# A change to a kernel

A Trainium2 kernel in raw Bass. Each change is traced through the code before it is run; then its result is given, and at the end why.

## The inputs

From the reference program:

~~~python
kernel_name = 'mk_seq_preln_d1_jaxref_r4_6bef95'
~~~

The reference program's inputs, by name, type and shape:

~~~text
L0_attn_x: float32 [16, 512, 256]
L0_attn_Wq: float32 [256, 256]
L0_attn_bq: float32 [256]
L0_attn_Wk: float32 [256, 256]
L0_attn_bk: float32 [256]
L0_attn_Wv: float32 [256, 256]
L0_attn_bv: float32 [256]
L0_attn_Wo: float32 [256, 256]
L0_attn_bo: float32 [256]
L0_attn_J_attn: float32 [16, 16, 16]
L0_attn_lambda_attn: float32 []
L0_ffn_ln_scale: float32 [256]
L0_ffn_ln_bias: float32 [256]
L0_ffn_gate_w: float32 [8, 256]
L0_ffn_Wg: float32 [8, 256, 512]
L0_ffn_Wu: float32 [8, 256, 512]
L0_ffn_Wd: float32 [8, 512, 256]
L0_ffn_sWg: float32 [256, 512]
L0_ffn_sWu: float32 [256, 512]
L0_ffn_sWd: float32 [512, 256]
~~~

## The kernel

This version passes the check below. Parts that the changes do not touch are left out, as marked.

~~~python
import concourse.bass as bass
from concourse import mybir
from contextlib import ExitStack
F32 = mybir.dt.float32
F32R = mybir.dt.float32r
BF16 = mybir.dt.bfloat16
I32 = mybir.dt.int32
ALU = mybir.AluOpType
ACT = mybir.ActivationFunctionType
AX = mybir.AxisListType
P = 128
NB, S, D = 16, 512, 256
H, HD = 16, 16
KT = D // P
TT = S // P
NT = NB * TT
HG = 4
G = H // HG
PG = P // HD
NE, INTER = 8, 512
IT = INTER // P
EPS = 1e-5
MASK = -1e30
NSLOT = 2 * NT + NE - 1
ZR = 3
# ... lines 26 to 28 left out
MROW = STACK
LOADS = 16 * 12
PROLOGUE, TAIL = -1, NB
SHARED_FIRST = 9
class Batch:
    def __init__(self, i, off):
        self.i, self.off = i, off
        self.v = off if isinstance(i, int) and i == 0 else i * 2 + off
        self.par = off % 2
        self.fixed = isinstance(i, int)
    def plus(self, k):
        return Batch(self.i, self.off + k)
    def half(self):
        return self.off // 2 if self.fixed else self.i + self.off // 2
    def at_least(self, n):
        return (not self.fixed) or self.off >= n
    def at_most(self, n):
        return (not self.fixed) or self.off <= n
# ... lines 47 to 76 left out
    for at, (step, pl, kind, j, rel) in enumerate(PIECES):
# ... lines 78 to 90 left out
def build(nc, x, wqT, bq, wkT, bk, wvT, bv, woT, bo, J, lam, lns, lnb, gwT, Wg, Wu, Wd, sWg, sWu, sWd, out):
# ... lines 92 to 94 left out
    x1_d = nc.dram_tensor("x1_d", [NB, P, TT, D], F32, kind="Internal").ap()
    ys_d = nc.dram_tensor("ys_d", [NT, P, D], F32, kind="Internal").ap()
# ... lines 97 to 99 left out
    with top:
        def sbt(ctx, name, shape, dt=F32):
            return ctx.enter_context(nc.sbuf_tensor(name, shape, dt))
# ... lines 103 to 106 left out
        xs_zeroed = top.enter_context(nc.semaphore("xs_zeroed"))
# ... lines 108 to 110 left out
        with ExitStack() as c:
            moe_stages(nc, c, sbt, lns, lnb, gwT, Wg, Wu, Wd, sWg, sWu, sWd, out,
                       x1_d, ys_d, xs_d, yo_d, ident, ones, mv2, eps)
def attention_stage(nc, ctx, sbt, x_v, wqT, bq, wkT, bk, wvT, bv, woT, bo, J, lam,
                    k_parts, q_parts, x1_d, xs_d, ident, ones, mv2, eps, xs_zeroed):
    def sb(name, shape, dt=F32):
        return sbt(ctx, name, shape, dt)
    def sem(name):
        return ctx.enter_context(nc.semaphore(name))
    wq = sb("wq", [P, KT, D])
    wk = sb("wk", [P, KT, D])
    wv = sb("wv", [P, KT, D])
    wo = sb("wo", [P, KT, D])
    bq_c = sb("bq_c", [P, 2])
    bk_c = sb("bk_c", [P, 2])
    bv_b = sb("bv_b", [P, D])
    bo_b = sb("bo_b", [P, D])
    lam_b = sb("lam_b", [P, 1])
    jb = sb("jb", [P, 2, P])
    ident_bf = sb("ident_bf", [P, P], BF16)
    mask_bf = sb("mask_bf", [P, P], BF16)
    mv1 = sb("mv1", [P, NT, 2])
    rstd1 = sb("rstd1", [P, NT])
    st1 = sb("st1", [P, 2, TT, 6])
    zrows = sb("zrows", [P, ZR * D])
    pace_v = sb("pace_v", [1, 1])
    with ExitStack() as c1:
        mvt = sbt(c1, "mvt", [P, 2, TT, 2])
        xs1 = sbt(c1, "xs1", [P, 4, TT, D])
        s_w = c1.enter_context(nc.semaphore("s_w"))
        s_j = c1.enter_context(nc.semaphore("s_j"))
        s_x = [c1.enter_context(nc.semaphore(f"s_x{r}")) for r in range(4)]
        s_jz = c1.enter_context(nc.semaphore("s_jz"))
        s_id0 = c1.enter_context(nc.semaphore("s_id0"))
        s_id = c1.enter_context(nc.semaphore("s_id"))
        s_st = c1.enter_context(nc.semaphore("s_st"))
        s_ag = c1.enter_context(nc.semaphore("s_ag"))
        s_cp = c1.enter_context(nc.semaphore("s_cp"))
        s_ep = c1.enter_context(nc.semaphore("s_ep"))
        s_sq = c1.enter_context(nc.semaphore("s_sq"))
        block = c1.enter_context(nc.Block())
        @block.sync
        def _(sp):
            for r in range(4):
                sp.dma_start(xs1[:, r], x_v[r]).then_inc(s_x[r], 16)
            with sp.Fori(1, NB // 4) as i:
                for r in range(4):
                    sp.wait_ge(s_st, (i - 1) * 16 + 4 * r + 4)
                    sp.nop(nofuse=True)
                    sp.dma_start(xs1[:, r], x_v[bass.ds(i * 4 + r, 1)].rearrange("o p t d -> (o p) t d")).then_inc(s_x[r], 16)
            sp.wait_ge(s_w, 16 * 11)
            sp.nop(nofuse=True)
            sp.wait_ge(s_j, 16 * H)
            sp.nop(nofuse=True)
        @block.scalar
        def _(act):
            for t, src in ((wq, wqT), (wk, wkT), (wv, wvT), (wo, woT)):
                act.dma_start(t[:], src.rearrange("(k p) n -> p k n", p=P)).then_inc(s_w, 16)
            for g in range(2):
                for t, src in ((bq_c, bq), (bk_c, bk)):
                    act.dma_start(t[:, g:g + 1], src[g * P:(g + 1) * P].rearrange("(p o) -> p o", o=1)).then_inc(s_w, 16)
            act.dma_start(bv_b[:], bv.rearrange("(o n) -> o n", o=1).to_broadcast([P, D])).then_inc(s_w, 16)
            act.dma_start(bo_b[:], bo.rearrange("(o n) -> o n", o=1).to_broadcast([P, D])).then_inc(s_w, 16)
            act.dma_start(lam_b[:], lam.rearrange("(o n) -> o n", o=1).to_broadcast([P, 1])).then_inc(s_w, 16)
            act.wait_ge(s_jz, 1)
            for h in range(H):
                r = (h % PG) * HD
                act.dma_start(jb[r:r + HD, h // PG, r:r + HD], J[h]).then_inc(s_j, 16)
            act.wait_ge(s_ep, 1)
            act.wait_ge(s_cp, NB)
            nc.scalar.activation(rstd1[:], mv1[:, :, 1], ACT.Sqrt, bias=eps[:, 0:1]).then_inc(s_sq, 1)
        @block.gpsimd
        def _(pool):
            nc.gpsimd.memset(jb[:], 0.0).then_inc(s_jz, 1)
            nc.gpsimd.memset(zrows[:], 0.0)
            nc.gpsimd.memset(ident[:], 0.0).then_inc(s_id0, 1)
            nc.gpsimd.memset(ident_bf[:], 0.0).then_inc(s_id0, 1)
            nc.gpsimd.memset(mask_bf[:], 0.0).then_inc(s_id0, 1)
            nc.gpsimd.memset(ones[:], 1.0).then_inc(s_id0, 1)
            pool.wait_ge(s_id0, 4)
            for t in (ident, ident_bf):
                nc.gpsimd.affine_select(out=t[:], in_=t[:], compare_op=ALU.not_equal, fill=1.0, base=0,
                                        pattern=[[-1, P]], channel_multiplier=1).then_inc(s_id, 1)
            nc.gpsimd.affine_select(out=mask_bf[:], in_=mask_bf[:], compare_op=ALU.is_ge, fill=MASK, base=0,
                                    pattern=[[-1, P]], channel_multiplier=1).then_inc(s_id, 1)
            pool.wait_ge(s_w, 16 * 11)
            pool.wait_ge(s_j, 16 * H)
            nc.gpsimd.tensor_scalar(jb[:], jb[:], lam_b[:, 0:1], None, ALU.mult).then_inc(s_id, 1)
        @block.vector
        def _(dve):
            nc.vector.memset(eps[:], EPS).then_inc(s_ep, 1)
            def stats(i, r, first):
                dve.wait_ge(s_x[r], i * 16 + 16 if not first else 16)
# ... lines 204 to 242 left out
    ps_rows = [ctx.enter_context(nc.psum_tensor(f"ps_rows{r}", [P, S], F32)) for r in range(2)]
    ps_cols = [ctx.enter_context(nc.psum_tensor(f"ps_cols{r}", [P, 2, S], F32)) for r in range(2)]
    ps_o = ctx.enter_context(nc.psum_tensor("ps_o", [P, S], F32))
    ps_m = ctx.enter_context(nc.psum_tensor("ps_m", [P, S], F32))
# ... lines 247 to 283 left out
    def _(pe):
        def piece(b, n, place):
            for kind, j, d, before in pieces_at(b, n, place):
                if before:
                    pe.wait_ge(taken[before[0]], count(*before))
                if kind == "xt":
                    pe.wait_ge(xn_ready, d.v + 1)
                    for t in range(TT):
                        mm = nc.tensor.transpose(ps_m[:, t * P:(t + 1) * P], xn[:, t, j * P:(j + 1) * P], ident[:])
                elif kind in ("k", "q"):
                    pe.wait_ge(taken["xt"], count("xt", 1, d))
                    w = wk if kind == "k" else wq
                    for k in range(KT):
                        mm = nc.tensor.matmul(ps_m[:], w[:, k, j * P:(j + 1) * P], xT[:, k], start=k == 0, stop=k == KT - 1)
                elif kind == "qj":
                    pe.wait_ge(kth_done, d.v * 4 + 3 + j)
                    mm = nc.tensor.matmul(ps_m[:], jb[:, j], th[:, j], start=True, stop=True)
                elif kind == "v":
                    for tt in range(2):
                        t = 2 * j + tt
                        for k in range(KT):
                            mm = nc.tensor.matmul(ps_m[:, tt * D:(tt + 1) * D], xT[:, k, t * P:(t + 1) * P], wv[:, k],
                                                  start=k == 0, stop=k == KT - 1)
                elif kind == "mt":
                    pe.wait_ge(nm_ready, d.v * G + j + 1)
                    for t in range(TT):
                        mm = nc.tensor.transpose(ps_m[:, t * P:(t + 1) * P], nm[:, t].bitcast(F32), ident[:])
                elif kind == "ot":
                    pe.wait_ge(o_taken, d.v * G + j + 1)
                    for t in range(TT):
                        mm = nc.tensor.transpose(ps_m[:, t * P:(t + 1) * P], osb[:, t * P:(t + 1) * P], ident[:])
                elif kind == "ont":
                    pe.wait_ge(taken["ot"], count("ot", G - 1, d))
                    for t in range(TT):
                        mm = nc.tensor.transpose(ps_m[:, t * P:(t + 1) * P], on[:, d.par, t, j * P:(j + 1) * P], ident[:])
                elif kind == "out":
                    pe.wait_ge(taken["ont"], count("ont", 1, d))
                    for tt in range(2):
                        t = 2 * j + tt
                        for k in range(KT):
                            mm = nc.tensor.matmul(ps_m[:, tt * D:(tt + 1) * D], onT[:, k, t * P:(t + 1) * P], wo[:, k],
                                                  start=k == 0, stop=k == KT - 1)
                mm.then_inc(ready[kind], 1)
        def rows(b, n, h):
# ... lines 328 to 339 left out
            bank = ps_rows[h % 2]
# ... lines 341 to 344 left out
        def cols(b, n, pair):
# ... lines 346 to 350 left out
            for e in range(2):
                hh = slot(b, g) + 2 * pair + e
                mm = nc.tensor.matmul(ps_cols[pair][:, e, jt * P:S], ks[0:MROW + 2, hh, jt * P:(jt + 1) * P],
                                      qs[0:MROW + 2, hh, jt * P:S], start=True, stop=True)
            mm.then_inc(cols_ready, 1)
        def pv(b, n):
# ... lines 357 to 362 left out
            for h in range(HG):
                mm = nc.tensor.matmul(ps_o[2 * HD * h:2 * HD * (h + 1), jt * P:S], vt[:, b.par, jt, g * HG + h],
# ... lines 365 to 450 left out
    def _(dve):
# ... lines 452 to 517 left out
        def statistics(d, t):
# ... lines 519 to 521 left out
            if t == TT - 1:
# ... lines 523 to 528 left out
                at = d.v * TT
# ... lines 530 to 585 left out
    def _(sp):
# ... lines 587 to 643 left out
        def batch(b):
            for n in range(STEPS):
# ... lines 646 to 668 left out
                if n in (9, 10, 11) and b.at_least(0) and b.at_most(NB - 2):
                    at = b.v * ZR + n - 9
# ... lines 671 to 686 left out
def moe_stages(nc, ctx, sbt, lns, lnb, gwT, Wg, Wu, Wd, sWg, sWu, sWd, out,
               x1_d, ys_d, xs_d, yo_d, ident, ones, mv2, eps):
    pos = sbt(ctx, "pos", [P, NT, 2], I32)
    wgt = [sbt(ctx, f"wgt{r}", [P, NT]) for r in range(2)]
    slot_e = sbt(ctx, "slot_e", [1, NSLOT], I32)
    rstd2 = sbt(ctx, "rstd2", [P, NT])
    shared_weights = (sWg, sWu, sWd)
    with ExitStack() as c:
        xall = sbt(c, "xall", [P, NT, D])
# ... lines 696 to 710 left out
def gate_stage(nc, ctx, sbt, lns, lnb, gwT, x1_d, ident, mv2, eps, rstd2, rr, logits, gws, gwb):
    def sb(name, shape, dt=F32):
        return sbt(ctx, name, shape, dt)
    def sem(name):
        return ctx.enter_context(nc.semaphore(name))
    RING = 4
# ... lines 717 to 722 left out
    ps_t = [ctx.enter_context(nc.psum_tensor(f"ps_gt{r}", [P, S], F32)) for r in range(4)]
    ps_l = [ctx.enter_context(nc.psum_tensor(f"ps_gl{r}", [P, TT, NE], F32)) for r in range(2)]
    w_loaded = sem("wg_loaded")
# ... lines 726 to 742 left out
        for t, src in ((gw, gwT),):
# ... lines 744 to 756 left out
    def _(pe):
        def step(i, r):
# ... lines 759 to 761 left out
            for k in range(KT):
                bank = KT * (r % 2) + k
                if later or r >= 2:
                    pe.wait_ge(turned_taken, (b - 2) * KT + k + 1)
                for t in range(TT):
                    mm = nc.tensor.transpose(ps_t[bank][:, t * P:(t + 1) * P], x1[:, r, t, k * P:(k + 1) * P], ident[:])
                mm.then_inc(turned, 1)
            if later or r >= 1:
                products(b - 1, (r - 1) % 2, later or r >= 3)
        def products(b, par, later):
# ... lines 772 to 774 left out
            for t in range(TT):
                for k in range(KT):
                    mm = nc.tensor.matmul(ps_l[par][:, t], xT[:, par, k, t * P:(t + 1) * P], gws[:, k],
                                          start=k == 0, stop=k == KT - 1)
            mm.then_inc(lg_ready, 1)
# ... lines 780 to 783 left out
    def _(act):
        nc.scalar.activation(rstd2[:], mv2[:, :, 1], ACT.Sqrt, bias=eps[:, 0:1]).then_inc(root, 1)
        def step(i, r):
            b = i * RING + r
            for k in range(KT):
                act.wait_ge(turned, b * KT + k + 1)
                if not isinstance(i, int) or r >= 2:
                    act.wait_ge(lg_ready, b - 1)
                nc.scalar.activation(xT[:, r % 2, k], ps_t[KT * (r % 2) + k][:], ACT.Copy).then_inc(turned_taken, 1)
# ... lines 793 to 796 left out
    def _(dve):
        dve.wait_ge(w_loaded, 16 * 5)
        for k in range(KT):
            nc.vector.tensor_scalar(gwb[:, k], gw[:, k], bi[:, k:k + 1], None, ALU.mult)
            nc.vector.tensor_scalar(gws[:, k], gw[:, k], sc[:, k:k + 1], None, ALU.mult).then_inc(gw_ready, 1)
        dve.wait_ge(root, 1)
        nc.vector.reciprocal(rstd2[:], rstd2[:]).then_inc(rs_ready, 1)
        dve.wait_ge(rs_ready, 1)
        nc.vector.tensor_tensor(v3[:], mv2[:, :, 1], rstd2[:], ALU.mult).then_inc(rs_ready, 1)
        dve.wait_ge(rs_ready, 2)
        nc.vector.tensor_tensor(v3[:], v3[:], rstd2[:], ALU.mult).then_inc(rs_ready, 1)
        def step(i, r):
            b = i * RING + r
            dve.wait_ge(lg_ready, b + 1)
            o = logits[:, b * TT:(b + 1) * TT] if isinstance(i, int) else logits[:, bass.ds(b * TT, TT)]
            nc.vector.tensor_copy(o, ps_l[r % 2][:]).then_inc(lg_taken, 1)
        over_fours(dve, step)
        dve.wait_ge(root, 2)
# ... lines 815 to 820 stand in the diff
            return sbt(ctx, name + tag, shape, dt)
        def sem(name):
# ... lines 823 to 850 stand in the diff
    def has(self, s):
        return s.at_least(0) and s.at_most(self.count - 1)
# ... lines 853 to 860 stand in the diff
        if s.at_least(2):
            eng.wait_ge(self.y_taken, (s.v - 1) * 2)
            eng.nop(nofuse=True)
        eng.dma_start(self.x1[:, s.par], self.batch_of(self.x1_d, s)).then_inc(self.x1_loaded[s.par], 16)
    def store(self, eng, s):
        if not self.has(s):
            return
        ys_v = self.ys_d.rearrange("(c t) p d -> c p t d", t=TT)
        for j in range(2):
# ... lines 870 to 875 stand in the diff
        nc = self.nc
# ... lines 877 to 909 stand in the diff
            self.gate_up(pe, s, 0)
        if self.has(s.plus(-1)):
            self.down(pe, s.plus(-1))
        if self.has(s):
            for i in range(1, IT):
                self.gate_up(pe, s, i)
                if i == 2:
                    self.transposes(pe, s.plus(1))
    def copies(self, act, s):
        if not self.has(s):
            return
        for k in range(KT):
# ... lines 922 to 928 stand in the diff
        for i in range(IT):
            act.wait_ge(self.g_ready, s.v * IT + i + 1)
# ... lines 931 to 938 stand in the diff
        dve.wait_ge(self.x1_loaded[s.par], (s.half() + 1) * 16)
        if s.at_least(2):
            dve.wait_ge(self.xt_ready, (s.v - 1) * KT)
        for t in range(TT):
            at = (s.v + self.base) * TT + t
            if s.fixed:
                m, rs = self.mv2[:, at, 0:1], self.rstd2[:, at:at + 1]
            else:
                m, rs = self.mv2[:, bass.ds(at, 1), 0], self.rstd2[:, bass.ds(at, 1)]
            a = self.nc.vector.tensor_scalar(self.x2[:, s.par, t], self.x1[:, s.par, t], m, rs, ALU.subtract, ALU.mult)
        a.then_inc(self.x2_ready, 1)
# ... lines 950 to 957 stand in the diff
            if s.at_least(1):
                dve.wait_ge(self.y_stored[j], s.v * 16)
            self.nc.vector.tensor_tensor(self.ysb[:, j], self.ps_y[j][:], self.x1[:, s.par, 2 * j:2 * j + 2], ALU.add)\
                .then_inc(self.y_taken, 1)
# ... lines 962 to 969 stand in the diff
    step(Batch(0, 0))
    step(Batch(0, 1))
    with eng.Fori(0, pairs) as i:
        step(Batch(i, 2))
        step(Batch(i, 3))
    for s in range(2 + 2 * pairs, 2 + 2 * pairs + tail):
        step(Batch(0, s))
def route_stage(nc, ctx, sbt, x1_d, xall, ones, mv2, rr, logits, gws, gwb, pos, wgt, slot_e):
    def sb(name, shape, dt=F32):
        return sbt(ctx, name, shape, dt)
    def sem(name):
        return ctx.enter_context(nc.semaphore(name))
    lower = sb("lower", [P, P])
    sgb = sb("sgb", [P, 2, NE])
    a = sb("ra", [P, NT, NE])
    b = sb("rb", [P, NT, NE])
    prob = sb("prob", [P, NT, NE])
    oh = [sb(f"oh{r}", [P, NT, NE]) for r in range(2)]
    rank = sb("rank", [P, NT, NE])
    m1 = sb("m1", [P, NT])
    m2 = sb("m2", [P, NT])
    cc = sb("cc", [P, NT])
    desc = sb("desc", [P, NE])
    one64 = sb("one64", [P, NT])
# ... lines 994 to 1000 left out
    ps_s = ctx.enter_context(nc.psum_tensor("ps_s", [P, 2, NE], F32))
# ... lines 1002 to 1016 left out
    def _(pe):
        for c, w in enumerate((gws, gwb)):
            for k in range(KT):
                mm = nc.tensor.matmul(ps_s[:, c], ones[:], w[:, k], start=k == 0, stop=k == KT - 1)
# ... lines 1021 to 1049 left out
    def _(dve):
# ... lines 1051 to 1059 left out
        def tt(o, x, y, op):
# ... lines 1061 to 1090 left out
        tt(rank[:], oh[0][:], oh[1][:], ALU.add).then_inc(chosen, 1)
# ... lines 1092 to 1102 left out
        then(nc.vector.tensor_scalar(tot[:], tot[:], float(P), None, ALU.mult))
        then(nc.vector.tensor_tensor_scan(incl[:], one64[:, 0:NE], tot[:], 0.0, ALU.mult, ALU.add))
        then(tt(base[:], incl[:], tot[:], ALU.subtract))
        then(tt(rank[:], rank[:], over_t(base[:]), ALU.add))
        for r in range(2):
            then(tt(a[:], rank[:], oh[r][:], ALU.mult))
            then(nc.vector.tensor_reduce(cc[:], a[:], AX.X, ALU.add))
            nc.vector.tensor_copy(pos[:, :, r], cc[:]).then_inc(pos_ready, 1)
            dve.wait_ge(pos_ready, r + 1)
        then(tt(cmp_[:], start[:].unsqueeze(2).to_broadcast([1, NSLOT, NE]),
                incl[0:1].unsqueeze(1).to_broadcast([1, NSLOT, NE]), ALU.is_ge))
        then(nc.vector.tensor_reduce(cnt[:], cmp_[:], AX.X, ALU.add))
        then(nc.vector.tensor_scalar(slot_e[:], cnt[:], float(NE - 1), None, ALU.min))
def scatter_stage(nc, ctx, sbt, shared_weights, x1_d, xall, ys_d, xs_d, ident, mv2, rstd2, pos):
    FIRST, RING = SHARED_FIRST, 4
    idx = [sbt(ctx, f"idx{q}", [P, 2], I32) for q in range(RING)]
    row = [sbt(ctx, f"row{q}", [P, D]) for q in range(RING)]
    staged = ctx.enter_context(nc.semaphore("staged"))
    normed = ctx.enter_context(nc.semaphore("normed"))
    scattered = [ctx.enter_context(nc.semaphore(f"scattered{q}")) for q in range(RING)]
    se = SharedExpert(nc, ctx, sbt, "_1", 0, FIRST, shared_weights, x1_d, ys_d, ident, mv2, rstd2)
    block = ctx.enter_context(nc.Block())
    def rounds(eng, step):
        over_rounds(eng, (FIRST - 3) // 2, FIRST - 1 - (FIRST - 3) // 2 * 2, step)
    @block.sync
    def _(sp):
        se.load(sp, Batch(0, 0))
        se.load_weights(sp)
        se.load(sp, Batch(0, 1))
        def step(s):
            se.store(sp, s.plus(-1))
            if s.at_least(1):
                se.load(sp, s.plus(1))
        rounds(sp, step)
        for j in range(2):
            sp.wait_ge(se.y_stored[j], FIRST * 16)
# ... lines 1139 to 1160 stand in the diff
                    norm_tile(s, 2 * i)
                    norm_tile(s, 2 * i + 1)
                se.vector_unit(dve, s, i)
        rounds(dve, step)
    @block.gpsimd
    def _(pool):
        def stage(t, q, n):
# ... lines 1168 to 1179 stand in the diff
                                             row[q][:], None).then_inc(scattered[q], 16)
        stage(0, 0, None)
        for q in range(1, RING):
            stage(q, q, None)
            scatter(q - 1)
        with pool.Fori(1, NT // RING) as i:
# ... lines 1186 to 1192 stand in the diff
def expert_stage(nc, ctx, sbt, Wg, Wu, Wd, xs_d, yo_d, ident, slot_e):
    def sb(name, shape, dt=F32):
        return sbt(ctx, name, shape, dt)
    def sem(name):
        return ctx.enter_context(nc.semaphore(name))
    GU = KT * INTER
    w_hi = sb("w_hi", [P, NE, 3, GU], F32R)
    w_lo = sb("w_lo", [P, NE, 3, GU], BF16)
    w_in = sb("w_in", [P, 3, GU])
    xr = sb("xr", [P, 2, D])
# ... lines 1203 to 1205 left out
    sg = sb("sg_e", [P, 2, INTER])
    h = sb("h_e", [P, 2, INTER])
    h_hi = sb("h_hi", [P, 2, IT, P], F32R)
    h_lo = sb("h_lo", [P, 2, IT, P], F32R)
    h_bf = sb("h_bf", [P, 2, IT, P], BF16)
    y = sb("y_e", [P, 2, D])
    ps_x = ctx.enter_context(nc.psum_tensor("ps_x", [P, KT, P], F32))
# ... lines 1213 to 1219 stand in the diff
    w0_hi = sem("w0_hi")
    p_hi = sem("p_hi")
    x_loaded = [sem(f"xe_loaded{r}") for r in range(2)]
    tx_ready = sem("tx_ready")
    xh_ready = sem("xh_ready")
    xb_ready = sem("xb_ready")
# ... lines 1226 to 1229 left out
    h_ready = sem("he_ready")
# ... lines 1231 to 1234 left out
    y_ready = sem("ye_ready")
    y_taken = sem("ye_taken")
# ... lines 1237 to 1240 left out
    def over_slots(eng, step):
        for s in range(3):
            step(Batch(0, s))
        with eng.Fori(0, (NSLOT - 5) // 2) as i:
# ... lines 1245 to 1253 left out
    def _(sp):
        for r in range(2):
            sp.dma_start(xr[:, r], xs_v[r]).then_inc(x_loaded[r], 16)
        def step(s):
# ... lines 1258 to 1261 left out
            if exists(s.plus(-2)):
                d = s.plus(-2)
                sp.wait_ge(y_taken, d.v + 1)
# ... lines 1265 to 1270 left out
    def _(pool):
        def load(e):
            for m, src in enumerate((Wg, Wu, Wd)):
                pool.dma_start(w_in[:, m].rearrange("p (k n) -> p k n", k=KT if m < 2 else IT),
                               src[e].rearrange("(k p) n -> p k n", p=P)).then_inc(w_loaded, 16)
        load(0)
        for e in range(1, NE):
            pool.wait_ge(w_ready, e * PARTS)
            load(e)
            pool.wait_ge(w_loaded, (e + 1) * 3 * 16)
            for m in range(3):
                nc.gpsimd.tensor_copy(w_hi[:, e, m], w_in[:, m]).then_inc(p_hi, 1)
# ... lines 1283 to 1287 left out
    def _(pe):
        def expert(s):
            at = slot_e[0:1, s.off:s.off + 1] if s.fixed else slot_e[0:1, bass.ds(s.v, 1)]
            return pe.value_load(at, min_val=0, max_val=NE - 1)
        def product(bank, n, hi, lo, bf, m, e, ready, count):
            width = GU // n
            w = [t[:, bass.ds(e, 1), m].rearrange("p o n -> p (o n)") for t in (w_hi, w_lo)]
            for at, (part, side) in enumerate(((hi, 0), (bf, 1), (lo, 0))):
                if ready:
                    pe.wait_ge(ready[at], count)
                for k in range(n):
                    mm = nc.tensor.matmul(bank, part[:, k], w[side][:, k * width:(k + 1) * width],
                                          start=at == 0 and k == 0, stop=at == 2 and k == n - 1)
            return mm
        def turn_rows(s):
            pe.wait_ge(x_loaded[s.par], (s.half() + 1) * 16)
            if s.at_least(1):
                for taken_by in (xh_ready, xl_ready):
                    pe.wait_ge(taken_by, s.v)
            for k in range(KT):
                mm = nc.tensor.transpose(ps_x[:, k], xr[:, s.par, k * P:(k + 1) * P], ident[:])
            mm.then_inc(tx_ready, 1)
        def gate(s, e):
# ... lines 1311 to 1313 left out
            product(ps_g[:], KT, x_hi[:, s.par], x_lo[:, s.par], x_bf[:, s.par], 0, e,
                    (xh_ready, xb_ready, xl_ready), s.v + 1).then_inc(g_ready, 1)
        def up(s, e):
            if s.at_least(1):
                pe.wait_ge(h_ready, s.v)
            product(ps_u[:], KT, x_hi[:, s.par], x_lo[:, s.par], x_bf[:, s.par], 1, e, None, 0).then_inc(u_ready, 1)
        def turn_hidden(s):
            pe.wait_ge(h_ready, s.v + 1)
            if s.at_least(1):
                for taken_by in (hh_ready, hl_ready):
                    pe.wait_ge(taken_by, s.v)
            for k in range(IT):
                mm = nc.tensor.transpose(ps_h[:, k], h[:, s.par, k * P:(k + 1) * P], ident[:])
# ... lines 1327 to 1335 stand in the diff
                e = expert(s)
                gate(s, e)
            if exists(s.plus(-1)):
# ... lines 1339 to 1348 stand in the diff
    def _(act):
        def take_rows(s):
            act.wait_ge(tx_ready, s.v + 1)
            if s.at_least(2):
                act.wait_ge(u_ready, s.v - 1)
            nc.scalar.activation(x_hi[:, s.par], ps_x[:], ACT.Copy).then_inc(xh_ready, 1)
            act.wait_ge(xh_ready, s.v + 1)
            nc.scalar.activation(x_bf[:, s.par], x_hi[:, s.par].bitcast(F32), ACT.Copy).then_inc(xb_ready, 1)
        def step(s):
            if exists(s):
                act.wait_ge(g_ready, s.v + 1)
                if s.at_least(2):
                    act.wait_ge(h_ready, s.v - 1)
                nc.scalar.activation(sg[:, s.par], ps_g[:], ACT.Silu).then_inc(sg_ready, 1)
            if exists(s.plus(-1)):
                d = s.plus(-1)
                act.wait_ge(th_ready, d.v + 1)
                if d.at_least(2):
                    act.wait_ge(y_ready, d.v - 1)
                nc.scalar.activation(h_hi[:, d.par], ps_h[:], ACT.Copy).then_inc(hh_ready, 1)
                act.wait_ge(hh_ready, d.v + 1)
                nc.scalar.activation(h_bf[:, d.par], h_hi[:, d.par].bitcast(F32), ACT.Copy).then_inc(hb_ready, 1)
            if s.at_most(NSLOT - 2):
                take_rows(s.plus(1))
        act.wait_ge(w_loaded, 3 * 16)
        for m in range(3):
            nc.scalar.activation(w_hi[:, 0, m], w_in[:, m], ACT.Copy).then_inc(w0_hi, 1)
        take_rows(Batch(0, 0))
        over_slots(act, step)
    @block.vector
    def _(dve):
        def take_rows(s):
            dve.wait_ge(xh_ready, s.v + 1)
            if s.at_least(2):
                dve.wait_ge(u_ready, s.v - 1)
            nc.vector.tensor_tensor(x_lo[:, s.par], ps_x[:], x_hi[:, s.par].bitcast(F32), ALU.subtract).then_inc(xl_ready, 1)
        def step(s):
            if exists(s.plus(-1)):
                d = s.plus(-1)
                dve.wait_ge(hh_ready, d.v + 1)
                if d.at_least(2):
                    dve.wait_ge(y_ready, d.v - 1)
                nc.vector.tensor_tensor(h_lo[:, d.par], ps_h[:], h_hi[:, d.par].bitcast(F32), ALU.subtract).then_inc(hl_ready, 1)
            if exists(s.plus(-2)):
                d = s.plus(-2)
# ... lines 1394 to 1408 stand in the diff
        take_rows(Batch(0, 0))
        over_slots(dve, step)
def combine_stage(nc, ctx, sbt, shared_weights, x1_d, yo_d, ys_d, out, ident, mv2, rstd2, pos, wgt):
    def sem(name):
        return ctx.enter_context(nc.semaphore(name))
    BASE = SHARED_FIRST
    ROUNDS = NB // 2
    acc = sbt(ctx, "acc", [P, 2, 2 * TT, D])
    yr = [[sbt(ctx, f"yr{q}{r}", [P, D]) for r in range(2)] for q in range(TT)]
# ... lines 1418 to 1420 left out
    staged = sem("ix_staged")
# ... lines 1422 to 1424 left out
    se = SharedExpert(nc, ctx, sbt, "_2", BASE, NB - BASE, shared_weights, x1_d, ys_d, ident, mv2, rstd2)
# ... lines 1426 to 1428 left out
    def round_of(view, s):
        return view[s.off] if s.fixed else view[bass.ds(s.v, 1)].rearrange("o p t d -> (o p) t d")
    def rounds(eng, step):
        over_rounds(eng, ROUNDS // 2 - 2, 2, step)
    @block.sync
    def _(sp):
        def load_acc(s):
            if s.at_least(2):
                sp.wait_ge(stored[s.par], s.half() * 16)
                sp.nop(nofuse=True)
                for j in range(2):
                    sp.wait_ge(se.y_stored[j], (s.v - 1 if s.at_most(ROUNDS - 2) else NB - BASE) * 16)
                    sp.nop(nofuse=True)
            sp.dma_start(acc[:, s.par], round_of(ys_v, s)).then_inc(acc_loaded[s.par], 16)
        se.load(sp, Batch(0, 0))
        se.load_weights(sp)
        se.load(sp, Batch(0, 1))
        load_acc(Batch(0, 0))
        def step(s):
            se.store(sp, s.plus(-1))
            if s.at_least(1):
                se.load(sp, s.plus(1))
            if s.at_most(ROUNDS - 3):
                load_acc(s.plus(1))
            if s.fixed and s.off == ROUNDS - 1:
                load_acc(s)
            sp.wait_ge(tile_done, (s.v + 1) * 2 * TT)
            sp.nop(nofuse=True)
            sp.dma_start(round_of(out_v, s), acc[:, s.par]).then_inc(stored[s.par], 16)
        rounds(sp, step)
        for r in range(2):
            sp.wait_ge(stored[r], ROUNDS // 2 * 16)
# ... lines 1461 to 1470 stand in the diff
    def _(pool):
        def stage(b, q):
            if b.at_least(1):
                pool.wait_ge(tile_done, b.v * TT + q - TT + 1)
            if q > 0 or b.at_least(1):
                pool.wait_ge(staged, b.v * TT + q)
            src = pos[:, b.off * TT + q] if b.fixed else pos[:, bass.ds(b.v * TT + q, 1)].rearrange("p o r -> p (o r)")
            nc.gpsimd.tensor_copy(ix[q][:], src).then_inc(staged, 1)
        def gather(q):
            for r in range(2):
                nc.gpsimd.indirect_dma_start(yr[q][r][:], None, yo_d[:, :],
                                             bass.IndirectOffsetOnAxis(ap=ix[q][:, r:r + 1], axis=0))\
                    .then_inc(gathered[q], 16)
        def step(b):
            for q in range(TT):
                stage(b, q)
                if not (b.fixed and b.off == 0 and q == 0):
                    gather((q - 1) % TT)
        over_rounds(pool, NB // 2 - 1, 0, step)
        pool.wait_ge(staged, NT)
        gather(TT - 1)
    @block.vector
    def _(dve):
        def add_tile(s, c):
            b, q = s.v * 2 + c // TT, c % TT
            dve.wait_ge(gathered[q], b * 32 + 32)
            at = b * TT + q
            k = slice(at, at + 1) if s.fixed else bass.ds(at, 1)
            nc.vector.scalar_tensor_tensor(out=acc[:, s.par, c], in0=yr[q][0][:], scalar=wgt[0][:, k],
                                           in1=acc[:, s.par, c], op0=ALU.mult, op1=ALU.add).then_inc(half_done, 1)
            dve.wait_ge(half_done, at + 1)
            nc.vector.scalar_tensor_tensor(out=acc[:, s.par, c], in0=yr[q][1][:], scalar=wgt[1][:, k],
# ... lines 1503 to 1508 stand in the diff
                if i == 0:
                    dve.wait_ge(acc_loaded[s.par], (s.half() + 1) * 16)
                add_tile(s, 2 * i)
                add_tile(s, 2 * i + 1)
        rounds(dve, step)
# ... lines 1514 to 1537 left out
~~~

## The check

Each version is built for the chip and then run in the instruction-level simulator with its race detector on. The run must end, and the outputs must be finite and agree with the reference within bounds. A version can fail by a data race, a semaphore race, a deadlock, NaN or inf, wrong values, a read of memory that it has not written, or a refusal by the build. The simulator fills memory that was never written with NaN and refuses most reads of bytes that still belong to an earlier tile. The race detector takes semaphore waits and drains, with what follows from them, as order. Queue order serves between TensorE's matmuls and transposes, except in the row-tile case below; on another engine it does not order a compute instruction's write after an earlier compute instruction's read, whatever the distance. It also counts as data races, when nothing orders them, two engines on one PSUM bank and 32-partition quadrant, reads included; two matmuls from different row tiles of one tiling mode into one bank and quadrant; and two Pool instructions in which different Q7 cores both read or both write the same 16 partitions, the cores being counted from each operand's start partition. A wait on an engine's compute instruction covers its earlier compute instructions. Most reads of SBUF or PSUM bytes last written under another tensor's name are refused, padding included.

## Change 1, to the kernel above

~~~diff
--- before.py
+++ after.py
@@ -815,6 +815,7 @@
         nc.vector.reciprocal(rr[:], rr[:]).then_inc(rs_ready, 1)
         dve.wait_ge(rs_ready, 4)
         nc.vector.tensor_tensor(rr[:], rr[:], rstd2[:], ALU.mult)
+PART_PAIRS = ((0, 0), (0, 1), (1, 0))
 class SharedExpert:
     def __init__(self, nc, ctx, sbt, tag, base, count, weights, x1_d, ys_d, ident, mv2, rstd2):
         def sb(name, shape, dt=F32):
@@ -823,28 +824,35 @@
             return ctx.enter_context(nc.semaphore(name + tag))
         self.nc, self.base, self.count, self.weights = nc, base, count, weights
         self.x1_d, self.ys_d, self.ident, self.mv2, self.rstd2 = x1_d, ys_d, ident, mv2, rstd2
-        self.wg = sb("swg", [P, KT, INTER])
-        self.wu = sb("swu", [P, KT, INTER])
-        self.wd = sb("swd", [P, IT, D])
+        self.w_in = sb("sw_in", [P, KT * INTER])
+        self.wg = sb("swg", [P, 2, KT, INTER], F32R)
+        self.wu = sb("swu", [P, 2, KT, INTER], F32R)
+        self.wd = sb("swd", [P, 2, IT, D], F32R)
         self.x1 = sb("x1s", [P, 2, TT, D])
         self.x2 = sb("x2n", [P, 2, TT, D])
-        self.x2T = sb("x2T", [P, 2, KT, S])
+        self.x2T = sb("x2T", [P, 2, 2, KT, S], F32R)
         self.sg = sb("sg", [P, 2, S])
-        self.hT = sb("hT", [P, 2, IT, S])
+        self.h = sb("h", [P, 2, S])
+        self.hT = sb("hT", [P, 2, 2, IT, S], F32R)
         self.ysb = sb("ysb", [P, 2, 2, D])
         self.ps_t = [ctx.enter_context(nc.psum_tensor(f"ps_t{r}" + tag, [P, S], F32)) for r in range(2)]
         self.ps_g = [ctx.enter_context(nc.psum_tensor(f"ps_g{r}" + tag, [P, S], F32)) for r in range(2)]
         self.ps_u = [ctx.enter_context(nc.psum_tensor(f"ps_u{r}" + tag, [P, S], F32)) for r in range(2)]
         self.ps_y = [ctx.enter_context(nc.psum_tensor(f"ps_y{r}" + tag, [P, 2, D], F32)) for r in range(2)]
         self.w_loaded = sem("w_loaded")
+        self.w_hi = sem("w_hi")
+        self.w_lo = sem("w_lo")
         self.x1_loaded = [sem(f"x1_loaded{r}") for r in range(2)]
         self.x2_ready = sem("x2_ready")
         self.xt_ready = sem("xt_ready")
-        self.xt_taken = sem("xt_taken")
+        self.xt_hi = sem("xt_hi")
+        self.xt_lo = sem("xt_lo")
         self.g_ready = sem("g_ready")
         self.u_ready = sem("u_ready")
         self.sg_ready = sem("sg_ready")
         self.h_ready = sem("h_ready")
+        self.h_hi = sem("h_hi")
+        self.h_lo = sem("h_lo")
         self.y_ready = sem("y_ready")
         self.y_taken = sem("y_taken")
         self.y_stored = [sem(f"y_stored{r}") for r in range(2)]
@@ -853,8 +861,11 @@
     def batch_of(self, view, s):
         return view[self.base + s.off] if s.fixed else view[bass.ds(s.v + self.base, 1)].rearrange("o p t d -> (o p) t d")
     def load_weights(self, eng):
-        for t, src in zip((self.wg, self.wu, self.wd), self.weights):
-            eng.dma_start(t[:], src.rearrange("(k p) n -> p k n", p=P)).then_inc(self.w_loaded, 16)
+        for m, (k, src) in enumerate(zip((KT, KT, IT), self.weights)):
+            if m:
+                eng.wait_ge(self.w_lo, m)
+            eng.dma_start(self.w_in[:].rearrange("p (k n) -> p k n", k=k), src.rearrange("(k p) n -> p k n", p=P))\
+                .then_inc(self.w_loaded, 16)
     def load(self, eng, s):
         if not self.has(s):
             return
@@ -870,6 +881,15 @@
             eng.wait_ge(self.y_taken, s.v * 2 + j + 1)
             eng.nop(nofuse=True)
             eng.dma_start(self.batch_of(ys_v, s)[:, 2 * j:2 * j + 2], self.ysb[:, j]).then_inc(self.y_stored[j], 16)
+    def split_weights_hi(self, act):
+        for m, w in enumerate((self.wg, self.wu, self.wd)):
+            act.wait_ge(self.w_loaded, (m + 1) * 16)
+            self.nc.scalar.activation(w[:, 0].rearrange("p k n -> p (k n)"), self.w_in[:], ACT.Copy).then_inc(self.w_hi, 1)
+    def split_weights_lo(self, dve):
+        for m, w in enumerate((self.wg, self.wu, self.wd)):
+            dve.wait_ge(self.w_hi, m + 1)
+            hi, lo = (w[:, c].rearrange("p k n -> p (k n)") for c in range(2))
+            self.nc.vector.tensor_tensor(lo, self.w_in[:], hi.bitcast(F32), ALU.subtract).then_inc(self.w_lo, 1)
     def transposes(self, pe, s):
         if not self.has(s):
             return
@@ -877,33 +897,35 @@
         pe.wait_ge(self.x2_ready, s.v + 1)
         for k in range(KT):
             if s.at_least(1):
-                pe.wait_ge(self.xt_taken, (s.v - 1) * KT + k + 1)
+                pe.wait_ge(self.xt_lo, (s.v - 1) * KT + k + 1)
             for t in range(TT):
                 mm = nc.tensor.transpose(self.ps_t[k][:, t * P:(t + 1) * P], self.x2[:, s.par, t, k * P:(k + 1) * P], self.ident[:])
             mm.then_inc(self.xt_ready, 1)
     def gate_up(self, pe, s, i):
         nc = self.nc
         if i == 0:
-            pe.wait_ge(self.xt_taken, (s.v + 1) * KT)
+            pe.wait_ge(self.xt_lo, (s.v + 1) * KT)
         for w, bank, freed, done in ((self.wg, self.ps_g, self.sg_ready, self.g_ready),
                                      (self.wu, self.ps_u, self.h_ready, self.u_ready)):
             if i >= 2 or s.at_least(1):
                 pe.wait_ge(freed, s.v * IT + i - 1)
-            for k in range(KT):
-                mm = nc.tensor.matmul(bank[i % 2][:], w[:, k, i * P:(i + 1) * P], self.x2T[:, s.par, k],
-                                      start=k == 0, stop=k == KT - 1)
+            for at, (wp, xp) in enumerate(PART_PAIRS):
+                for k in range(KT):
+                    mm = nc.tensor.matmul(bank[i % 2][:], w[:, wp, k, i * P:(i + 1) * P], self.x2T[:, s.par, xp, k],
+                                          start=at == 0 and k == 0, stop=at == 2 and k == KT - 1)
             mm.then_inc(done, 1)
     def down(self, pe, s):
         nc = self.nc
-        pe.wait_ge(self.h_ready, s.v * IT + IT)
+        pe.wait_ge(self.h_lo, s.v * IT + IT)
         for j in range(2):
             if s.at_least(1):
                 pe.wait_ge(self.y_taken, s.v * 2 + j - 1)
             for tt in range(2):
                 t = 2 * j + tt
-                for i in range(IT):
-                    mm = nc.tensor.matmul(self.ps_y[j][:, tt], self.hT[:, s.par, i, t * P:(t + 1) * P], self.wd[:, i],
-                                          start=i == 0, stop=i == IT - 1)
+                for at, (hp, wp) in enumerate(PART_PAIRS):
+                    for i in range(IT):
+                        mm = nc.tensor.matmul(self.ps_y[j][:, tt], self.hT[:, s.par, hp, i, t * P:(t + 1) * P], self.wd[:, wp, i],
+                                              start=at == 0 and i == 0, stop=at == 2 and i == IT - 1)
             mm.then_inc(self.y_ready, 1)
     def tensor_round(self, pe, s):
         if self.has(s):
@@ -922,7 +944,7 @@
             act.wait_ge(self.xt_ready, s.v * KT + k + 1)
             if s.at_least(2):
                 act.wait_ge(self.u_ready, (s.v - 1) * IT)
-            self.nc.scalar.activation(self.x2T[:, s.par, k], self.ps_t[k][:], ACT.Copy).then_inc(self.xt_taken, 1)
+            self.nc.scalar.activation(self.x2T[:, s.par, 0, k], self.ps_t[k][:], ACT.Copy).then_inc(self.xt_hi, 1)
     def scalar_round(self, act, s):
         if not self.has(s):
             return
@@ -931,8 +953,16 @@
             if i >= 2 or s.at_least(1):
                 act.wait_ge(self.h_ready, s.v * IT + i - 1)
             self.nc.scalar.activation(self.sg[:, i % 2], self.ps_g[i % 2][:], ACT.Silu).then_inc(self.sg_ready, 1)
+            if i:
+                self.upper(act, s, i - 1)
             if i == 2:
                 self.copies(act, s.plus(1))
+        self.upper(act, s, IT - 1)
+    def upper(self, act, s, i):
+        act.wait_ge(self.h_ready, s.v * IT + i + 1)
+        if s.at_least(2):
+            act.wait_ge(self.y_ready, (s.v - 1) * 2)
+        self.nc.scalar.activation(self.hT[:, s.par, 0, i], self.h[:, i % 2], ACT.Copy).then_inc(self.h_hi, 1)
     def norm(self, dve, s):
         if not self.has(s):
             return
@@ -950,8 +980,21 @@
     def product(self, dve, s, i):
         dve.wait_ge(self.u_ready, s.v * IT + i + 1)
         dve.wait_ge(self.sg_ready, s.v * IT + i + 1)
-        self.nc.vector.tensor_tensor(self.hT[:, s.par, i], self.sg[:, i % 2], self.ps_u[i % 2][:], ALU.mult)\
+        if i >= 2 or s.at_least(1):
+            dve.wait_ge(self.h_lo, s.v * IT + i - 1)
+        self.nc.vector.tensor_tensor(self.h[:, i % 2], self.sg[:, i % 2], self.ps_u[i % 2][:], ALU.mult)\
             .then_inc(self.h_ready, 1)
+    def lower(self, dve, s, i):
+        dve.wait_ge(self.h_hi, s.v * IT + i + 1)
+        self.nc.vector.tensor_tensor(self.hT[:, s.par, 1, i], self.h[:, i % 2], self.hT[:, s.par, 0, i].bitcast(F32), ALU.subtract)\
+            .then_inc(self.h_lo, 1)
+    def lower_rows(self, dve, s):
+        if not self.has(s):
+            return
+        for k in range(KT):
+            dve.wait_ge(self.xt_hi, s.v * KT + k + 1)
+            self.nc.vector.tensor_tensor(self.x2T[:, s.par, 1, k], self.ps_t[k][:], self.x2T[:, s.par, 0, k].bitcast(F32),
+                                         ALU.subtract).then_inc(self.xt_lo, 1)
     def outputs(self, dve, s):
         for j in range(2):
             dve.wait_ge(self.y_ready, s.v * 2 + j + 1)
@@ -962,8 +1005,13 @@
     def vector_unit(self, dve, s, i):
         if self.has(s):
             self.product(dve, s, i)
+        if i and self.has(s):
+            self.lower(dve, s, i - 1)
         if i == 0 and self.has(s.plus(-1)):
+            self.lower(dve, s.plus(-1), IT - 1)
             self.outputs(dve, s.plus(-1))
+        if i == 2 and self.has(s):
+            self.lower_rows(dve, s.plus(1))
         if i == 1 and s.at_least(1):
             self.norm(dve, s.plus(1))
 def over_rounds(eng, pairs, tail, step):
@@ -1139,22 +1187,27 @@
     @block.tensor
     def _(pe):
         se.transposes(pe, Batch(0, 0))
-        pe.wait_ge(se.w_loaded, 3 * 16)
+        pe.wait_ge(se.w_lo, 3)
         rounds(pe, lambda s: se.tensor_round(pe, s))
     @block.scalar
     def _(act):
+        se.split_weights_hi(act)
         se.copies(act, Batch(0, 0))
         rounds(act, lambda s: se.scalar_round(act, s))
     @block.vector
     def _(dve):
         se.norm(dve, Batch(0, 0))
         se.norm(dve, Batch(0, 1))
+        se.split_weights_lo(dve)
+        se.lower_rows(dve, Batch(0, 0))
         def norm_tile(s, c):
             at = s.v * 2 * TT + c
             k = slice(at, at + 1) if s.fixed else bass.ds(at, 1)
             tile = xall[:, at] if s.fixed else xall[:, k].rearrange("p o e -> p (o e)")
             mean = mv2[:, at, 0:1] if s.fixed else mv2[:, k, 0]
-            nc.vector.tensor_scalar(tile, tile, mean, rstd2[:, k], ALU.subtract, ALU.mult).then_inc(normed, 1)
+            if s.at_least(1) or c >= RING:
+                dve.wait_ge(scattered[c % RING], (s.v * 2 * TT // RING + c // RING if s.fixed else s.v * (2 * TT // RING) + c // RING) * 32)
+            nc.vector.tensor_scalar(row[c % RING][:], tile, mean, rstd2[:, k], ALU.subtract, ALU.mult).then_inc(normed, 1)
         def step(s):
             for i in range(IT):
                 if s.at_most(NB // 2 - 1):
@@ -1168,12 +1221,10 @@
             if n is not None:
                 pool.wait_ge(scattered[q], n * 32)
             if n is not None or q > 0:
-                pool.wait_ge(staged, t * 2)
-            k = slice(t, t + 1) if isinstance(t, int) else bass.ds(t, 1)
-            one = (lambda ap: ap[:, t]) if isinstance(t, int) else (lambda ap: ap[:, k].rearrange("p o e -> p (o e)"))
-            nc.gpsimd.tensor_copy(idx[q][:], one(pos)).then_inc(staged, 1)
-            pool.wait_ge(normed, t + 1)
-            nc.gpsimd.tensor_copy(row[q][:], one(xall)).then_inc(staged, 1)
+                pool.wait_ge(normed, t)
+                pool.wait_ge(staged, t)
+            one = pos[:, t] if isinstance(t, int) else pos[:, bass.ds(t, 1)].rearrange("p o e -> p (o e)")
+            nc.gpsimd.tensor_copy(idx[q][:], one).then_inc(staged, 1)
         def scatter(q):
             for r in range(2):
                 nc.gpsimd.indirect_dma_start(xs_d[:, :], bass.IndirectOffsetOnAxis(ap=idx[q][:, r:r + 1], axis=0),
@@ -1186,7 +1237,8 @@
             for q in range(RING):
                 stage(i * RING + q, q, i)
                 scatter((q - 1) % RING)
-        pool.wait_ge(staged, NT * 2)
+        pool.wait_ge(normed, NT)
+        pool.wait_ge(staged, NT)
         scatter(RING - 1)
         for q in range(RING):
             pool.wait_ge(scattered[q], NT // RING * 32)
@@ -1213,7 +1265,7 @@
     ps_g = ctx.enter_context(nc.psum_tensor("ps_ge", [P, INTER], F32))
     ps_u = ctx.enter_context(nc.psum_tensor("ps_ue", [P, INTER], F32))
     ps_h = ctx.enter_context(nc.psum_tensor("ps_h", [P, IT, P], F32))
-    ps_y = ctx.enter_context(nc.psum_tensor("ps_ye", [P, D], F32))
+    ps_y = [ctx.enter_context(nc.psum_tensor(f"ps_ye{r}", [P, D], F32)) for r in range(2)]
     PARTS = 6
     w_loaded = sem("we_loaded")
     w_ready = sem("we_ready")
@@ -1327,9 +1379,9 @@
             mm.then_inc(th_ready, 1)
         def down(s):
             e = expert(s)
-            if s.at_least(1):
-                pe.wait_ge(y_taken, s.v)
-            product(ps_y[:], IT, h_hi[:, s.par], h_lo[:, s.par], h_bf[:, s.par], 2, e,
+            if s.at_least(2):
+                pe.wait_ge(y_taken, s.v - 1)
+            product(ps_y[s.par][:], IT, h_hi[:, s.par], h_lo[:, s.par], h_bf[:, s.par], 2, e,
                     (hh_ready, hb_ready, hl_ready), s.v + 1).then_inc(y_ready, 1)
         def step(s):
             if exists(s):
@@ -1339,10 +1391,10 @@
                 turn_hidden(s.plus(-1))
             if exists(s.plus(-2)):
                 down(s.plus(-2))
+            if s.at_most(NSLOT - 2):
+                turn_rows(s.plus(1))
             if exists(s):
                 up(s, e)
-            if s.at_most(NSLOT - 2):
-                turn_rows(s.plus(1))
         turn_rows(Batch(0, 0))
         over_slots(pe, step)
     @block.scalar
@@ -1394,15 +1446,15 @@
                 dve.wait_ge(y_ready, d.v + 1)
                 if d.at_least(2):
                     dve.wait_ge(y_stored[d.par], d.half() * 16)
-                nc.vector.tensor_copy(y[:, d.par], ps_y[:]).then_inc(y_taken, 1)
+                nc.vector.tensor_copy(y[:, d.par], ps_y[d.par][:]).then_inc(y_taken, 1)
+            if s.at_most(NSLOT - 2):
+                take_rows(s.plus(1))
             if exists(s):
                 dve.wait_ge(u_ready, s.v + 1)
                 dve.wait_ge(sg_ready, s.v + 1)
                 if s.at_least(2):
                     dve.wait_ge(th_ready, s.v - 1)
                 nc.vector.tensor_tensor(h[:, s.par], sg[:, s.par], ps_u[:], ALU.mult).then_inc(h_ready, 1)
-            if s.at_most(NSLOT - 2):
-                take_rows(s.plus(1))
         for m in range(3):
             dve.wait_ge(w0_hi, m + 1)
             nc.vector.tensor_tensor(w_lo[:, 0, m], w_in[:, m], w_hi[:, 0, m].bitcast(F32), ALU.subtract).then_inc(w_ready, 2)
@@ -1461,10 +1513,11 @@
     @block.tensor
     def _(pe):
         se.transposes(pe, Batch(0, 0))
-        pe.wait_ge(se.w_loaded, 3 * 16)
+        pe.wait_ge(se.w_lo, 3)
         rounds(pe, lambda s: se.tensor_round(pe, s))
     @block.scalar
     def _(act):
+        se.split_weights_hi(act)
         se.copies(act, Batch(0, 0))
         rounds(act, lambda s: se.scalar_round(act, s))
     @block.gpsimd
@@ -1503,6 +1556,8 @@
                                            in1=acc[:, s.par, c], op0=ALU.mult, op1=ALU.add).then_inc(tile_done, 1)
         se.norm(dve, Batch(0, 0))
         se.norm(dve, Batch(0, 1))
+        se.split_weights_lo(dve)
+        se.lower_rows(dve, Batch(0, 0))
         def step(s):
             for i in range(IT):
                 se.vector_unit(dve, s, i)
~~~

### Trace

1. Hunks in order.
- Hunk 1 adds `PART_PAIRS`.
- Hunk 2 adds `w_in`, `h` and `w_hi`, `w_lo`, `xt_hi`, `xt_lo`, `h_hi`, `h_lo`. It gives `wg`, `wu`, `wd`, `x2T`, `hT` a hi/lo axis in F32R and drops `xt_taken`.
- `load_weights` now sends three DMAs through one `w_in`, with waits on `w_lo`.
- `split_weights_hi` (Scalar) and `split_weights_lo` (Vector) are new.
- `transposes`, `gate_up` and `down` wait on `xt_lo` and `h_lo`, and run three part products per bank.
- `copies`, `upper`, `lower`, `lower_rows`, `product` and `vector_unit` make the hi/lo parts of rows and hidden values.
- The scatter stage calls the splits, and `norm_tile` writes `row` instead of `xall`. Pool's `stage` copies only indices, and its counts change from `t * 2` to `t`.
- The expert stage gets two `ps_y` banks, and `turn_rows` and `take_rows` move earlier.
- The combine stage calls the splits too.

2. Space. Per partition, the shared expert holds `w_in` 4 KiB, weights 3 x 8 = 24, `x1` 8, `x2` 8, `x2T` 16, `sg` 4, `h` 4, `hT` 32, `ysb` 4, which makes 104 KiB. Scatter adds `xall` at 64 x 256 x 4 = 64 KiB and `row` at 4 KiB, so 172 KiB plus small tensors. That is well below the roughly 208 KiB usable. The shared expert's PSUM stays at eight banks.

3. Are the new operands legal? `self.nc.vector.tensor_tensor(lo, self.w_in[:], hi.bitcast(F32), ALU.subtract)` has two SBUF inputs, both from partition 0, and a 4-byte output. `lower_rows` has one PSUM input and one SBUF input, and the Trainium skill's PSUM page allows at most one tensor input from PSUM. Both matmul operands in `gate_up` and `down` are F32R, and each bank output is 512 fp32 or 256 fp32 wide. `start=at == 0 and k == 0` opens each group once. In `down`, the group for `tt=1` opens after that for `tt=0` has closed, so no open sum loses its bits. Nothing here gives a refusal.

4. Does `load_weights` make progress? SP in scatter runs `se.load(sp, Batch(0, 0))`, then `se.load_weights(sp)`, then `se.load(sp, Batch(0, 1))`, all unchanged lines. Inside `load_weights`:
- m=0: no wait. The DMA into `w_in` adds 16 to `w_loaded`.
- m=1: `eng.wait_ge(self.w_lo, m)` needs `w_lo` >= 1.
- m=2: needs `w_lo` >= 2.
Only after these does SP reach `load(Batch(0, 1))`, whose DMA increments `x1_loaded[1]`.

5. Who raises `w_lo`? Only `split_weights_lo`, by `.then_inc(self.w_lo, 1)` on Vector. For m=0 it needs `w_hi` >= 1. Scalar gives that: `split_weights_hi` is first on its queue, waits for `w_loaded` >= 16, and writes the hi part of `wg`. So `w_hi` = 1 is reached without trouble. The open question is when Vector arrives at `split_weights_lo`.

6. Vector's scatter queue is `se.norm(dve, Batch(0, 0))`, `se.norm(dve, Batch(0, 1))`, `se.split_weights_lo(dve)`. The first norm waits for `x1_loaded[0]` >= 16, which SP's first DMA meets, and `x2_ready` becomes 1. The second norm has `par` = 1 % 2 = 1 and `half()` = 1 // 2 = 0, so `dve.wait_ge(self.x1_loaded[s.par], (s.half() + 1) * 16)` asks for `x1_loaded[1]` >= 16. Could `norm` return early instead? Its `has` is `s.at_least(0) and s.at_most(self.count - 1)`. With count `FIRST` = 9, Batch(0, 1) exists, so the wait is emitted.

7. Does any other instruction raise `x1_loaded[1]`? The only increment is in `load`, as `self.x1_loaded[s.par]`. SP's calls with an odd batch are `load(Batch(0, 1))` and those in `step`, all queued behind `load_weights`. The engine's instruction stream runs in program order through waits. So SP holds at `w_lo` >= 1, Vector holds at `x1_loaded[1]` >= 16, and each needs an instruction queued behind the other's wait. The values at rest are `w_loaded` 16, `w_hi` 1, `w_lo` 0, `x1_loaded[0]` 16 and `x1_loaded[1]` 0. The cycle does not depend on timing.

8. What do the other engines do meanwhile? PE transposes batch 0 once `x2_ready` = 1, then stops at `pe.wait_ge(se.w_lo, 3)`. Scalar does hi part 0, then waits for `w_loaded` >= 32. Pool copies `idx[0]`, then for `stage(1, 1, None)` waits for `normed` >= 1, which Vector's later `norm_tile` would give. None of them can release SP or Vector. Before the change the three weight DMAs had no wait, so SP went on to batch 1 at once.

9. Is there a race among the instructions that do run? The hi copy reads `w_in` after `w_loaded` >= 16. The second DMA into `w_in` is held back by `w_lo`. The transposes write `ps_t`, which nothing reads before `xt_ready`, and Scalar never gets that far. No conflict appears ahead of the stall.

10. The remaining places, briefly. In combine, SP again runs `load`, `load_weights`, `load(Batch(0, 1))`, with count 16 - 9 = 7, and Vector again puts both norms before the split, so the same cycle stands there. In the scatter ring, tile 4 waits for `scattered[0]` >= 32, two DMAs of 16, which matches one ring pass. `idx` copy t=1 waits for `staged` 1 and `normed` 1, and the scatter of tile 0 follows those waits, so `row[0]` and `idx[0]` are both written by then.

11. The expert stage. The `ps_y` banks alternate, and `pe.wait_ge(y_taken, s.v - 1)` for slot 2 asks for 1, the copy of slot 0 from the same bank. `turn_rows` for s+1 waits for `xh_ready` and `xl_ready` of slot s, which were taken one step earlier, so moving it ahead of `up` adds no cycle there. Whether two 1 KiB PSUM tensors get separate banks does not matter to a run that stops earlier.

12. Weighing. The build has no visible reason to refuse, and the stages before scatter are untouched. The first fault, certain on every schedule, is the scatter stage's mutual wait: SP on `w_lo` and Vector on `x1_loaded[1]`. The forecast is that the run stops there and never finishes.

Verdict before the run: it deadlocks (chance of passing: 2 in 100).

### Result

The version deadlocked.

~~~text
DeadlockException: Deadlock detected!
simulate(): machine quiescent with 24 timeline(s) still parked — deadlock:
  core 0 I-10009: parked on SemWait { wait: SyncWait { sync_type: semaphore, id: 195, ant_name: Some("w_loaded_1"), wait_mode: sem_ge_imm, wait_value: Some(32), wait_reg: None }, receive_overhead_ns: 8 }
  core 0 I-10213: parked on SemWait { wait: SyncWait { sync_type: semaphore, id: 199, ant_name: Some("x1_loaded1_1"), wait_mode: sem_ge_imm, wait_value: Some(16), wait_reg: None }, receive_overhead_ns: 7 }
[cut]
~~~

## Trying a fix

Steps 6 and 7 found it: `x1_loaded1_1` below 16 is Vector's second norm, and `w_loaded_1` below 32 is Scalar's second hi split, from step 8. The message is cut. Issuing the batch-1 load before `load_weights` breaks the cycle; step 10's combine copy needs the same.

~~~diff
--- before.py
+++ after.py
@@ -1176,6 +1176,6 @@
     def _(sp):
         se.load(sp, Batch(0, 0))
+        se.load(sp, Batch(0, 1))
         se.load_weights(sp)
-        se.load(sp, Batch(0, 1))
         def step(s):
             se.store(sp, s.plus(-1))
@@ -1494,6 +1494,6 @@
             sp.dma_start(acc[:, s.par], round_of(ys_v, s)).then_inc(acc_loaded[s.par], 16)
         se.load(sp, Batch(0, 0))
+        se.load(sp, Batch(0, 1))
         se.load_weights(sp)
-        se.load(sp, Batch(0, 1))
         load_acc(Batch(0, 0))
         def step(s):
~~~

Batch 1's load has no wait, so both norms finish, Vector reaches the splits, and `w_lo` climbs to 3. No buffer or count changes. The remaining risk is what the stall hid: the `h` and `hT` hand-offs, the `row` ring, the reordered expert steps and the F32R accuracy. The printed counts of these close, and the expert stage already uses hi/lo parts, so a pass is likely. Chance of passing: 87 in 100.

The patched version stopped with an error in the simulator.

~~~text
RuntimeError: Attempt to wait on semaphore #114 g_ready_2 but uncleared and last updated by s_sq
~~~

### A second try, on top of the first

The deadlock is gone; a fault it hid now shows. Semaphore 114 was `s_sq` in attention, and `g_ready_2` received it uncleared. The core has 256, of which some are reserved. Change 1 swaps `xt_taken` for six new semaphores, a net 5 more per shared expert and 19 in all. The first message puts `w_loaded_1` at 195, so the first expert ends at 213. The expert stage likely takes 22 and combine's own 11, parts of both being left out, so `w_loaded_2` is 247, `xt_lo_2` 255, and `g_ready_2` the first of ten reused. The old 14 apiece would end exactly at 255. This repair saves five per expert. Counters raised in a fixed order by one engine can share, and `w_loaded` can use `y_stored[0]`, whose stores come after every weight load. Moving the second norm behind `lower_rows` makes the shared row count regular.

~~~diff
--- before.py
+++ after.py
@@ -840,21 +840,17 @@
         self.ps_u = [ctx.enter_context(nc.psum_tensor(f"ps_u{r}" + tag, [P, S], F32)) for r in range(2)]
         self.ps_y = [ctx.enter_context(nc.psum_tensor(f"ps_y{r}" + tag, [P, 2, D], F32)) for r in range(2)]
-        self.w_loaded = sem("w_loaded")
-        self.w_hi = sem("w_hi")
-        self.w_lo = sem("w_lo")
         self.x1_loaded = [sem(f"x1_loaded{r}") for r in range(2)]
-        self.x2_ready = sem("x2_ready")
         self.xt_ready = sem("xt_ready")
         self.xt_hi = sem("xt_hi")
-        self.xt_lo = sem("xt_lo")
-        self.g_ready = sem("g_ready")
-        self.u_ready = sem("u_ready")
+        self.x2_ready = self.xt_lo = sem("xt_lo")
+        self.g_ready = self.u_ready = sem("gu_ready")
         self.sg_ready = sem("sg_ready")
         self.h_ready = sem("h_ready")
-        self.h_hi = sem("h_hi")
-        self.h_lo = sem("h_lo")
+        self.h_hi = self.w_hi = sem("h_hi")
+        self.h_lo = self.w_lo = sem("h_lo")
         self.y_ready = sem("y_ready")
         self.y_taken = sem("y_taken")
         self.y_stored = [sem(f"y_stored{r}") for r in range(2)]
+        self.w_loaded = self.y_stored[0]
     def has(self, s):
         return s.at_least(0) and s.at_most(self.count - 1)
@@ -895,8 +891,8 @@
             return
         nc = self.nc
-        pe.wait_ge(self.x2_ready, s.v + 1)
+        pe.wait_ge(self.x2_ready, s.v * 3 + 1)
         for k in range(KT):
             if s.at_least(1):
-                pe.wait_ge(self.xt_lo, (s.v - 1) * KT + k + 1)
+                pe.wait_ge(self.xt_lo, (s.v - 1) * 3 + k + 2)
             for t in range(TT):
                 mm = nc.tensor.transpose(self.ps_t[k][:, t * P:(t + 1) * P], self.x2[:, s.par, t, k * P:(k + 1) * P], self.ident[:])
@@ -905,5 +901,5 @@
         nc = self.nc
         if i == 0:
-            pe.wait_ge(self.xt_lo, (s.v + 1) * KT)
+            pe.wait_ge(self.xt_lo, (s.v + 1) * 3)
         for w, bank, freed, done in ((self.wg, self.ps_g, self.sg_ready, self.g_ready),
                                      (self.wu, self.ps_u, self.h_ready, self.u_ready)):
@@ -917,5 +913,5 @@
     def down(self, pe, s):
         nc = self.nc
-        pe.wait_ge(self.h_lo, s.v * IT + IT)
+        pe.wait_ge(self.h_lo, s.v * IT + IT + 3)
         for j in range(2):
             if s.at_least(1):
@@ -944,5 +940,5 @@
             act.wait_ge(self.xt_ready, s.v * KT + k + 1)
             if s.at_least(2):
-                act.wait_ge(self.u_ready, (s.v - 1) * IT)
+                act.wait_ge(self.u_ready, (s.v - 1) * (2 * IT))
             self.nc.scalar.activation(self.x2T[:, s.par, 0, k], self.ps_t[k][:], ACT.Copy).then_inc(self.xt_hi, 1)
     def scalar_round(self, act, s):
@@ -950,5 +946,5 @@
             return
         for i in range(IT):
-            act.wait_ge(self.g_ready, s.v * IT + i + 1)
+            act.wait_ge(self.g_ready, s.v * (2 * IT) + 2 * i + 1)
             if i >= 2 or s.at_least(1):
                 act.wait_ge(self.h_ready, s.v * IT + i - 1)
@@ -979,12 +975,12 @@
         a.then_inc(self.x2_ready, 1)
     def product(self, dve, s, i):
-        dve.wait_ge(self.u_ready, s.v * IT + i + 1)
+        dve.wait_ge(self.u_ready, s.v * (2 * IT) + 2 * i + 2)
         dve.wait_ge(self.sg_ready, s.v * IT + i + 1)
         if i >= 2 or s.at_least(1):
-            dve.wait_ge(self.h_lo, s.v * IT + i - 1)
+            dve.wait_ge(self.h_lo, s.v * IT + i + 2)
         self.nc.vector.tensor_tensor(self.h[:, i % 2], self.sg[:, i % 2], self.ps_u[i % 2][:], ALU.mult)\
             .then_inc(self.h_ready, 1)
     def lower(self, dve, s, i):
-        dve.wait_ge(self.h_hi, s.v * IT + i + 1)
+        dve.wait_ge(self.h_hi, s.v * IT + i + 4)
         self.nc.vector.tensor_tensor(self.hT[:, s.par, 1, i], self.h[:, i % 2], self.hT[:, s.par, 0, i].bitcast(F32), ALU.subtract)\
             .then_inc(self.h_lo, 1)
@@ -1000,5 +996,5 @@
             dve.wait_ge(self.y_ready, s.v * 2 + j + 1)
             if s.at_least(1):
-                dve.wait_ge(self.y_stored[j], s.v * 16)
+                dve.wait_ge(self.y_stored[j], (s.v + 3 * (1 - j)) * 16)
             self.nc.vector.tensor_tensor(self.ysb[:, j], self.ps_y[j][:], self.x1[:, s.par, 2 * j:2 * j + 2], ALU.add)\
                 .then_inc(self.y_taken, 1)
@@ -1184,5 +1180,5 @@
         rounds(sp, step)
         for j in range(2):
-            sp.wait_ge(se.y_stored[j], FIRST * 16)
+            sp.wait_ge(se.y_stored[j], (FIRST + 3 * (1 - j)) * 16)
     @block.tensor
     def _(pe):
@@ -1198,7 +1194,7 @@
     def _(dve):
         se.norm(dve, Batch(0, 0))
-        se.norm(dve, Batch(0, 1))
         se.split_weights_lo(dve)
         se.lower_rows(dve, Batch(0, 0))
+        se.norm(dve, Batch(0, 1))
         def norm_tile(s, c):
             at = s.v * 2 * TT + c
@@ -1490,5 +1486,5 @@
                 sp.nop(nofuse=True)
                 for j in range(2):
-                    sp.wait_ge(se.y_stored[j], (s.v - 1 if s.at_most(ROUNDS - 2) else NB - BASE) * 16)
+                    sp.wait_ge(se.y_stored[j], ((s.v - 1 if s.at_most(ROUNDS - 2) else NB - BASE) + 3 * (1 - j)) * 16)
                     sp.nop(nofuse=True)
             sp.dma_start(acc[:, s.par], round_of(ys_v, s)).then_inc(acc_loaded[s.par], 16)
@@ -1556,7 +1552,7 @@
                                            in1=acc[:, s.par, c], op0=ALU.mult, op1=ALU.add).then_inc(tile_done, 1)
         se.norm(dve, Batch(0, 0))
-        se.norm(dve, Batch(0, 1))
         se.split_weights_lo(dve)
         se.lower_rows(dve, Batch(0, 0))
+        se.norm(dve, Batch(0, 1))
         def step(s):
             for i in range(IT):
~~~

Each expert returns to 14 semaphores, which should end at 255. Rows now count three per batch, one norm then two lower parts; gate and up count two per tile; weight parts shift `h_hi` and `h_lo` by 3, and `y_stored[0]` by 48. The risk is a wrong total at an edge batch, or too few semaphores saved if a left-out line takes more than assumed. The scatter stage already ran, so a pass is likely. Chance of passing: 85 in 100.

The patched version passed the check.

The pass confirms that both wait cycles are gone and that no reused semaphore is met uncleared. The patch cures both faults and keeps the hi/lo split, but the second norm now starts behind the weight split and `lower_rows`. The numbering past 213 rested on left-out lines. If it is right, no spare semaphore remains. By the printed queues, that move alone would also break each wait cycle, so the pass does not show that the reordered loads are needed. No run tested that move alone, and the patched version was not run on a chip.

## Why change 1 failed

Queue order decides the first fault: on SP and on Vector, a queued instruction does not run before a wait ahead of it on the same engine. The Trainium skill's architecture page gives each engine its own instruction stream, synchronised only through semaphores, so a chip would hang too (not run). Before the change `load_weights` had no wait, so the same order was safe.

The second fault has another rule. The same page gives 256 hardware semaphores per NeuronCore. An identifier that a finished stage gave back can be handed out again, and the simulator refuses a wait on it while it still carries the old owner's updates. A wait for at least a count could otherwise pass on the leftover value. The smaller set of semaphores protected the combine stage before the change: it met no uncleared one.

Sharing one semaphore is sound where its increments come in one known order and every wait counts all of them up to its own event, as the patched counts do.

The trace in hindsight. Steps 4 to 7 decided the first fault and hold. Step 10 named the same cycle in combine, where the count is 16 - 9 = 7 and Batch(0, 1) exists; the first try reordered that queue as well. Steps 2 and 3 checked space and operands, but no step counted semaphores, and the net growth of five per shared expert was the second fault. The patched version's pass settles the doubts over space, operands, the scatter ring and the expert-stage reordering for the build and the simulator only.

To carry over. When a DMA sequence gains waits because it now shares one staging buffer, check whether the engine that meets those waits first needs a load queued behind them on the issuing engine, and do so at every call site. When a change adds semaphores and finished stages give theirs back uncleared, count them over the whole kernel as well.
